# A change to a kernel

A Trainium2 kernel in raw Bass. Each change is traced through the code before it is run; then its result is given, and at the end why.

## The inputs

From the reference program:

~~~python
kernel_name = 'mk_early_fusion_embed_d1_tok_img768_r4_56ce98'
~~~

The reference program's inputs, by name, type and shape:

~~~text
x: float32 [8, 3, 96, 96]
x_txt: int32 [8, 128]
mask_BS_i1_0: int32 [8, 128]
L0_tok_conv_w: float32 [192, 3, 16, 16]
L0_tok_conv_b: float32 [192]
L0_tok_pos_table: float32 [1024, 192]
L0_txt_emb_word: float32 [8000, 192]
L0_txt_emb_pos: float32 [1024, 192]
L0_txt_emb_ln_s: float32 [192]
L0_txt_emb_ln_b: float32 [192]
L0_txt_Wq: float32 [4, 192, 192]
L0_txt_bq: float32 [4, 192]
L0_txt_Wk: float32 [4, 192, 192]
L0_txt_bk: float32 [4, 192]
L0_txt_Wv: float32 [4, 192, 192]
L0_txt_bv: float32 [4, 192]
L0_txt_Wo: float32 [4, 192, 192]
L0_txt_bo: float32 [4, 192]
L0_txt_ln1_s: float32 [4, 192]
L0_txt_ln1_b: float32 [4, 192]
L0_txt_W1: float32 [4, 192, 768]
L0_txt_b1: float32 [4, 768]
L0_txt_W2: float32 [4, 768, 192]
L0_txt_b2: float32 [4, 192]
L0_txt_ln2_s: float32 [4, 192]
L0_txt_ln2_b: float32 [4, 192]
L0_attn_w_q: float32 [192, 192]
L0_attn_w_k: float32 [192, 192]
L0_attn_w_v: float32 [192, 192]
L0_attn_w_o: float32 [192, 192]
L0_attn_b_o: float32 [192]
L0_ffn_in_weight: float32 [768, 192]
L0_ffn_in_bias: float32 [768]
L0_ffn_out_weight: float32 [768, 192]
~~~

## The kernel

This version passes the check below. Parts that the changes do not touch are left out, as marked.

~~~python
from contextlib import ExitStack
import numpy as np
import concourse.bass as bass
from concourse import mybir
F32 = mybir.dt.float32
F32R = mybir.dt.float32r
I32 = mybir.dt.int32
U32 = mybir.dt.uint32
ALU = mybir.AluOpType
ACT = mybir.ActivationFunctionType
AX_X = mybir.AxisListType.X
B, T, D, H, HD, L, FF = 8, 128, 192, 12, 16, 4, 768
IMG_SIDE, PATCH, CH = 96, 16, 3
NI = (IMG_SIDE // PATCH) ** 2
N = NI + T
NH = N // 2
# ... lines 17 to 25 left out
PAIRS = B // 2
STEPS = L * PAIRS
W = 64
# ... lines 29 to 31 left out
MASKED = -1e30
PADKEYS = W
# ... lines 34 to 38 left out
JR, JC = 3, 6
JT = 8
def program(nc, a_, out):
    ctx = ExitStack()
    with ctx:
        def sb(name, shape, dt=F32):
            return ctx.enter_context(nc.sbuf_tensor(name, shape, dt))
        def sem(name):
            return ctx.enter_context(nc.semaphore(name))
        def sems(name, n):
            return [sem(f"{name}{i}") for i in range(n)]
# ... lines 50 to 69 left out
        ids = sb("ids", [T, B], I32)
        ids_low = sb("ids_low", [T, B], I32)
        ids_up = sb("ids_up", [T, B], I32)
        rows = sb("rows", [T, B], I32)
        emb_pos = sb("emb_pos", [T, D])
        emb_ln = sb("emb_ln", [T, 2, D])
        e_stats = sb("e_stats", [T, B, 6])
        e_mv = sb("e_mv", [T, B, 2])
        e_var = sb("e_var", [T, B])
        e_rstd = sb("e_rstd", [T, B])
        mask0 = sb("mask0", [128, B, T])
        mask = sb("mask", [128, STEPS, 2, T])
# ... lines 82 to 84 left out
        hid = sb("hid", [128, STEPS + PAIRS, 2, D])
# ... lines 86 to 88 left out
        words = borrowed(4, B * D).rearrange("p (b d) -> p b d", b=B)
        patches = borrowed(8, PC * IT * IP).rearrange("p (c t) -> p c t", c=PC)
        conv_w = borrowed(13, PC * D).rearrange("p (c d) -> p c d", c=PC)
        key_mask = borrowed(16, B * T).bitcast(I32).rearrange("p (b t) -> p b t", b=B)
# ... lines 93 to 130 left out
        jpT = mask[:].rearrange("p s u t -> p (s u t)")[0:NH, 0:2 * H * N].rearrange("p (k h t) -> p k h t", k=2, h=H)
# ... lines 132 to 135 left out
        jaT = sb("jaT", [KD + 1, KT, PT])
        jz = sb("jz", [128, 3, D])
        jst = sb("jst", [128, 3, 6])
        jmv = sb("jmv", [128, 3, 2])
        jve = sb("jve", [128, 3])
        jrs = sb("jrs", [128, 3])
        jn = sb("jn", [128, 3, D])
        jx1T = sb("jx1T", [KD + 1, KT, PT])
        jf = sb("jf", [128, FC, PT])
        jout = sb("jout", [128, 3, D])
        TILES = ((0, 128, 0), (1, 128, T + IP), (2, IP, T))
        banks_s = ctx.enter_context(nc.psum_tensor("banks_s", [128, 4, 512], F32))
        banks_m = ctx.enter_context(nc.psum_tensor("banks_m", [128, 4, 512], F32))
        bank = [banks_s[:, i, :] for i in range(4)] + [banks_m[:, i, :] for i in range(4)]
        TXT = bank[4:8]
        def score_bank(i):
            return bank[(0, 1, 2, 3, 2, 3)[i]]
        def turned_bank(i):
            return bank[i % 2]
        weighed = banks_m[:, 2:4, :].rearrange("p b c -> p (b c)")
        IMG_AT = (0, 3)
        def up_at(y, c):
            return TXT[2] if c == 2 and isinstance(y, int) and y == STEPS - 1 else TXT[(3, 1, 0)[c]]
        def down_at(y):
            return TXT[2] if isinstance(y, int) and y >= STEPS - 2 else TXT[0]
        UP_IN = (5, 6, 7, 4)
        def words_in(q):
            return bank[7][:, 0:2 * D]
        def image_in(q):
            return bank[4 if q == 1 else 6][0:IP, 0:D]
# ... lines 166 to 172 stand in the diff
        ok_w = {n: sem(f"s_ok_{n}") for n in ("wqk", "wv", "wo", "ln1", "w1", "w2", "ln2")}
        s_sel = sem("s_head_selectors")
        s_ident, s_vset, s_pset = sem("s_ident"), sem("s_vector_constants"), sem("s_pool_constants")
        s_ids_step, s_rows = sem("s_ids_step"), sem("s_rows_ready")
        s_e = sems("s_embedding_step", 4)
        s_img_ps = sems("s_img_psum", 2)
        s_evar, s_erstd = sem("s_evar"), sem("s_erstd")
        s_mask0, s_band, s_mask_ok = sem("s_mask0"), sem("s_band"), sem("s_mask_ready")
        s_img = [sem(f"s_img_ready{i}") for i in range(2)]
        s_hid = sem("s_hid_ready")
        s_pair_in, s_hT_ps, s_hT = sem("s_pair_in"), sem("s_hT_psum"), sem("s_hT")
        s_qk_ps = sem("s_qk_psum")
        s_qk8, s_q4, s_k4 = sem("s_first_queries_and_keys"), sem("s_last_queries"), sem("s_last_keys")
        def half_qk(s, g):
            return 2 * s + g + 1
        def scored(s, g):
            return 2 * s + g + 1
        s_v_ps, s_va = sem("s_v_psum"), sem("s_va")
        s_score, s_masked, s_max, s_centred, s_prob, s_pT_ps, s_pT, s_pv = (sem(f"s_{n}") for n in (
            "score", "masked", "max", "centred", "prob", "pT_psum", "pT", "pv"))
        def group(s, i):
            return TS * s + i + 1
        s_ot, s_ob = sem("s_weighed_copied"), sem("s_weighed_turned_back")
        def both(s, n):
            return 2 * s + n + 1
        s_norm = sems("s_norm", 3)
        s_att, s_aT_ps, s_aT, s_wo_ps = sem("s_att"), sem("s_aT_psum"), sem("s_aT"), sem("s_wo_psum")
        s_z = sems("s_z", 2)
        s_st, s_mv, s_ve, s_rs = sems("s_stats", 2), sems("s_mean_var", 2), sems("s_var_eps", 2), sems("s_rstd", 2)
        s_scl = sems("s_scaled", 2)
        s_h1, s_h1b, s_h1T_ps, s_h1T = sem("s_h1"), sem("s_h1_with_bias"), sem("s_h1T_psum"), sem("s_h1T")
        s_up, s_gelu, s_down = sems("s_up_psum", 3), sems("s_gelu", 3), sem("s_down_psum")
        s_stored = sem("s_result_stored")
        x_st, x_mv, x_ve, x_rs, x_n, x_T_ps, x_T = (sem(f"x_{n}") for n in ("stats", "mean_var", "var_eps", "rstd", "norm", "T_ps", "T"))
        j_qv_ps, j_qv, j_k_ps, j_k, j_v_ps, j_va = (sem(f"j_{n}") for n in ("qv_ps", "qv", "k_ps", "k", "v_ps", "values"))
        j_score, j_max, j_prob_s, j_pT_ps, j_pT, j_pv = (sem(f"j_{n}") for n in ("score", "max", "prob", "pT_ps", "pT", "pv"))
        def nth(b, i):
            return JT * b + i + 1
        j_ot, j_ob, j_rden, j_att, j_aT_ps, j_aT, j_wo_ps = (sem(f"j_{n}") for n in ("ot", "ob", "rden", "att", "aT_ps", "aT", "wo_ps"))
        def third(q, t):
            return 3 * q + t + 1
        j_z, j_st, j_mv, j_ve, j_rs, j_n = (sem(f"j_{n}") for n in ("z", "stats", "mean_var", "var_eps", "rstd", "norm"))
        j_x1T_ps, j_x1T, j_up, j_gelu, j_down, j_out = (sem(f"j_{n}") for n in ("x1T_ps", "x1T", "up", "gelu", "down", "out"))
        block = ctx.enter_context(nc.Block())
        @block.sync
        def _(sp):
            sp.dma_start(ids[:], a_["ids"]).then_inc(s_ids, 16)
            sp.dma_start(emb_pos[:], a_["emb_pos"]).then_inc(s_embtab, 16)
            sp.dma_start(emb_ln[:], a_["emb_ln"].partition_broadcast(T)).then_inc(s_embtab, 16)
            sp.dma_start(ident[:], a_["ident"]).then_inc(s_ident, 16)
            sp.dma_start(low_rows[:], a_["low_rows"]).then_inc(s_ident, 16)
            weights = (("wqk", s_qk_ps), ("wv", s_v_ps), ("wo", s_wo_ps), ("ln1", s_h1b), ("w1", s_up[2]), ("w2", s_z[1]), ("ln2", s_hid))
            before = {"ln2": PAIRS, "w2": 1}
            each = {"wqk": 2}
            landings = {"wqk": 144, "wv": 32, "wo": 32, "ln1": 32, "w1": 32, "w2": 16, "ln2": 16}
            def load(name, l):
                if name == "w2":
                    sp.dma_start(w2[:], a_["w2"][bass.ds(l, 1)].rearrange("o (c p) d -> p (o c) d", p=128)).then_inc(dma_w[name], 16)
                elif name == "wqk":
                    for rows_, k in ((slice(0, KD), 0), (slice(0, KD), 1), (slice(KD, KD + 1), 1)):
                        once = a_["wqkv"][bass.ds(l, 1), rows_, k, 0:2 * QKP].rearrange("o p (n c d) -> (o p) n c d", n=2 * H, c=2)
                        for lo, n, at in ((0, H, 0), (H + 8, 4, D), (H, 8, D + 64)):
                            sp.dma_start(wqk[rows_, k, at:at + n * HD].rearrange("p (n d) -> p n d", n=n), once[:, lo:lo + n, 0, :]).then_inc(dma_w[name], 16)
                elif name in ("ln1", "ln2"):
                    src = a_[name][bass.ds(l, 1)].rearrange("o a d -> (o a) d").partition_broadcast(128)
                    sp.dma_start({"ln1": ln1, "ln2": ln2}[name][:], src).then_inc(dma_w[name], 16)
                    if name == "ln1":
                        sp.dma_start(b2[:], a_["b2"][bass.ds(l, 1), :].partition_broadcast(128).rearrange("p o d -> p (o d)")).then_inc(dma_w[name], 16)
                else:
                    dst = {"wv": wv, "wo": wo, "w1": w1}[name]
                    src = {"wv": a_["wqkv"][:, :, :, 2 * QKP:2 * QKP + D], "wo": a_["wo"], "w1": a_["w1"]}[name]
                    for rows_ in (slice(0, KD), slice(KD, KD + 1)):
                        sp.dma_start(dst[rows_], src[bass.ds(l, 1), rows_].rearrange("o p k d -> (o p) k d")).then_inc(dma_w[name], 16)
# ... lines 246 to 254 stand in the diff
            sp.dma_start(img_pos[:], a_["img_pos"]).then_inc(s_conv, 16)
            loaded("wqk", 0)
            loaded("wv", 0)
            for name, _ in weights[2:]:
                load(name, 0)
            for name, _ in weights[2:]:
                loaded(name, 0)
            sp.dma_start(jwqkv[:], a_["jwqkv"]).then_inc(s_jw, 16)
            for dst, name in ((jwo, "jwo"), (jw1, "jw1")):
                for rows_ in (slice(0, KD), slice(KD, KD + 1)):
                    sp.dma_start(dst[rows_], a_[name][rows_]).then_inc(s_jw, 16)
            sp.dma_start(jw2[:], a_["jw2"].rearrange("(c p) d -> p c d", p=128)).then_inc(s_jw, 16)
            for k in range(KT):
                for c, lo in ((0, 0), (1, 2 * D)):
                    sp.dma_start(jwqv[:, k, :, c, :], a_["jwqkv"][:, k, lo:lo + D].rearrange("p (h d) -> p h d", h=H)).then_inc(s_jw, 16)
            with sp.Fori(1, L) as l:
                for name, last_use in weights:
                    sp.wait_ge(last_use, PAIRS * each.get(name, 1) * l + before.get(name, 0))
                    load(name, l)
                    loaded(name, l)
            for q in range(PAIRS):
                for u in range(2):
                    sp.wait_ge(j_out, third(q, u))
                    sp.dma_start(out[2 * q + u, NI:N], jout[:, u, :]).then_inc(s_stored, 16)
                sp.wait_ge(j_out, third(q, 2))
                for u in range(2):
                    sp.dma_start(out[2 * q + u, 0:NI], jout[u * NI:(u + 1) * NI, 2, :]).then_inc(s_stored, 16)
            sp.wait_ge(s_stored, 64 * PAIRS)
        @block.gpsimd
        def _(pool):
            g = nc.gpsimd
            def gather(p):
                for b in (2 * p, 2 * p + 1):
                    g.indirect_dma_start(words[:, b, :], None, a_["emb_word"],
                                         bass.IndirectOffsetOnAxis(ap=rows[:, b:b + 1].bitcast(U32), axis=0)
                                         ).then_inc(s_words[p], 16)
# ... lines 291 to 303 left out
                pool.wait_ge(s_ve[which], done)
                g.tensor_tensor(rs[which][:], ve[which][:], neg_half[:, 0:2], ALU.pow).then_inc(s_rs[which], 1)
            def centre_steps(s, lo, hi):
                for i in range(lo, hi):
                    pool.wait_ge(s_max, group(s, i))
                    m = mx[:, i, :].unsqueeze(2).to_broadcast([128, R, T])
                    g.tensor_tensor(ps[i][:], ps[i][:], m, ALU.subtract).then_inc(s_centred, 1)
            def with_bias(y):
                pool.wait_ge(s_h1, y + 1)
                pool.wait_ge(ok_w["ln1"], y + 1)
                pool.wait_ge(s_z[1], y + 1)
                g.tensor_tensor(h1b[:], h1[:], b2[:].unsqueeze(1).to_broadcast([128, 2, D]), ALU.add).then_inc(s_h1b, 1)
            def step(s, first=False, second=False, last=False):
                centre_steps(s, 0, 4)
                if first:
                    e_rstd_of(2)
                if not first:
                    rstd(0, s)
                centre_steps(s, 4, TS)
                if first:
                    e_rstd_of(3)
                if not first:
                    with_bias(s - 1)
                if not first and not second:
                    rstd(1, s - 1)
                if not last and (not isinstance(s, int) or s + 2 < STEPS):
                    stage(s + 2)
            pool.wait_ge(s_rows, 1)
            gather(0)
            g.memset(eps[:, 0, :], EPS_TXT)
# ... lines 334 to 350 stand in the diff
            with pool.Fori(2, STEPS - 1) as s:
                step(s)
            step(STEPS - 1, last=True)
            def x_rstd(n):
                pool.wait_ge(x_mv, n + 1)
                g.tensor_tensor(xve[:], xmv[:, :, 1], eps[:, 1, :], ALU.add).then_inc(x_ve, 1)
                pool.wait_ge(x_ve, n + 1)
                g.tensor_tensor(xrs[:], xve[:], neg_half[:], ALU.pow).then_inc(x_rs, 1)
            def j_rstd(q, tiles=slice(0, 3), n=None):
                n = q + 1 if n is None else n
                pool.wait_ge(j_mv, n)
                g.tensor_tensor(jve[:, tiles], jmv[:, tiles, 1], eps[:, 1, tiles], ALU.add).then_inc(j_ve, 1)
                pool.wait_ge(j_ve, n)
                g.tensor_tensor(jrs[:, tiles], jve[:, tiles], neg_half[:, tiles], ALU.pow).then_inc(j_rs, 1)
            x_rstd(0)
            x_rstd(1)
            rstd(0, STEPS)
            with_bias(STEPS - 1)
            rstd(1, STEPS - 1)
            x_rstd(2)
            rstd(1, STEPS)
            j_rstd(0)
            x_rstd(3)
            j_rstd(1)
            j_rstd(2)
            j_rstd(LAST, slice(0, 1), LAST + 1)
            j_rstd(LAST, slice(1, 3), LAST + 2)
        @block.scalar
        def _(act):
            a = nc.scalar
            def first_queries_and_keys(s, first):
# ... lines 382 to 384 left out
                a.activation(q8[:], TXT[2][:, 0:2 * T].rearrange("p (u t) -> p u t", u=2), ACT.Copy)
                for j in range(2):
                    i = a.activation(k8[:, :, j, :], TXT[2][:, 2 * T:4 * T].rearrange("p (u t) -> p u t", u=2), ACT.Copy, scale=sel[:, j:j + 1])
                i.then_inc(s_qk8, 1)
            def last_queries(s, first):
# ... lines 390 to 392 left out
                a.activation(q4[:], TXT[2][0:64, 0:2 * T].rearrange("p (u t) -> p u t", u=2), ACT.Copy).then_inc(s_q4, 1)
            def values(s, first):
# ... lines 395 to 397 left out
                a.activation(va[:, :, :, 0:HD], TXT[1][:, 0:2 * D].rearrange("p (u h d) -> p u h d", u=2, h=H), ACT.Copy).then_inc(s_va, 1)
            def weighed_out(y, first):
                for n, (lo, hi) in enumerate(((0, 4), (4, TS))):
                    act.wait_ge(s_pv, both(y, n))
                    if n == 0 and not first:
                        act.wait_ge(s_ob, y)
                    a.activation(ot[:, lo:hi, :], weighed[:, lo * T:hi * T].rearrange("p (i t) -> p i t", t=T), ACT.Copy).then_inc(s_ot, 1)
            def transposed_attention(y, first):
                act.wait_ge(s_aT_ps, y + 1)
                if not first:
                    act.wait_ge(s_wo_ps, y)
                a.activation(aT[0:KD, :, :], TXT[1][0:KD, :].rearrange("p (k t) -> p k t", k=KT), ACT.Copy).then_inc(s_aT, 1)
            def gelu(y, c, first=False):
                act.wait_ge(s_up[c], y + 1)
                if c == 0 and not first:
                    act.wait_ge(s_down, y)
                a.activation(f[:, 2 * c:2 * c + 2, :], up_at(y, c).rearrange("p (c t) -> p c t", c=2), ACT.Gelu).then_inc(s_gelu[c], 1)
            def prob(s, i):
                act.wait_ge(s_centred, group(s, i))
                a.activation(ps[i][:], ps[i][:], ACT.Exp, scale=SCALE).then_inc(s_prob, 1)
            def prob_T(s, i, first):
                act.wait_ge(s_pT_ps, group(s, i))
                if not first:
                    act.wait_ge(s_pv, both(s - 1, 1))
                a.activation(pT[i][:].rearrange("p r t -> p (r t)"), turned_bank(i), ACT.Copy).then_inc(s_pT, 1)
            def step(s, first, second=False, last=False):
                if not first:
                    weighed_out(s - 1, second)
                values(s, first)
                prob(s, 0)
                prob(s, 1)
                if not first:
# ... lines 430 to 441 stand in the diff
                if not last:
                    last_queries(s + 1, False)
                prob(s, 5)
                if not first:
                    gelu(s - 1, 0, second)
                prob_T(s, 4, first)
                if not first:
                    gelu(s - 1, 1)
                prob_T(s, 5, first)
                if not first:
                    gelu(s - 1, 2)
# ... lines 453 to 466 stand in the diff
                step(s, False)
            step(STEPS - 1, False, last=True)
            weighed_out(STEPS - 1, False)
            def j_queries_and_values(n, half, at):
                act.wait_ge(j_qv_ps, 2 * n + half + 1)
                if n >= 2 and half == 0:
                    act.wait_ge(j_score, 4 * n - 4)
                    act.wait_ge(j_v_ps, 3 * n - 3)
                a.activation(jqv[n % 2].rearrange("p u (t c) -> p u t c", c=H)[:, :, :, JC * half:JC * half + JC],
                             bank[at][:, 0:JR * N].rearrange("p (u t c) -> p u t c", u=2, c=JC), ACT.Copy).then_inc(j_qv, 1)
            def j_keys(n, half, at):
                act.wait_ge(j_k_ps, 2 * n + half + 1)
                if n >= 2 and half == 0:
                    act.wait_ge(j_score, 4 * n - 4)
                a.activation(jk[n % 2].rearrange("p u (t c) -> p u t c", c=H)[:, :, :, JC * half:JC * half + JC],
                             bank[at][:, 0:JR * N].rearrange("p (u t c) -> p u t c", u=2, c=JC), ACT.Copy, scale=-SCALE).then_inc(j_k, 1)
            def j_values(n, third_, at):
                act.wait_ge(j_v_ps, third(n, third_))
                if n >= 2 and third_ == 0:
                    act.wait_ge(j_pv, 2 * n - 2)
                to = jva[n % 2][:].rearrange("p u k l r d -> p (u k l) r d")[:, 4 * third_:4 * third_ + 4, :, 0:HD]
                a.activation(to, bank[at][0:NH, :].rearrange("p (i r d) -> p i r d", i=4, r=R)[:, :, :, HD:STRIP], ACT.Copy).then_inc(j_va, 1)
            def j_prob(b, *tiles):
                for i in tiles:
                    r = i % 4
                    act.wait_ge(j_max, nth(b, i))
                    if b or i >= 4:
                        act.wait_ge(j_pT_ps, nth(b, i) - 4)
                    for l in range(JR):
                        m = a.activation(jps[r][:, l, :], bank[r][0:NH, l * N:(l + 1) * N], ACT.Exp, bias=jmx[:, i, l:l + 1], scale=-1.0)
                    m.then_inc(j_prob_s, 1)
            def j_prob_T(b, *tiles):
                if b:
                    act.wait_ge(j_pv, b)
                for i in tiles:
# ... lines 502 to 504 left out
                    a.activation(to, bank[r][0:NH, 0:JR * N].rearrange("p (l k t) -> p l k t", l=JR, k=2), ACT.Copy).then_inc(j_pT, 1)
            def j_weighed(b):
# ... lines 507 to 510 left out
                src = bank[0 if b == B - 1 else 4][:, 0:JR * N].rearrange("p (l t) -> p l t", l=JR)
                a.activation(jot[:, :, T + u * NI:T + (u + 1) * NI], src[:, :, 0:NI], ACT.Copy)
                a.activation(jot[:, :, u * (T + IP):u * (T + IP) + T], src[:, :, NI:N], ACT.Copy).then_inc(j_ot, 1)
            def j_transposed_attention(q):
# ... lines 515 to 517 left out
                a.activation(jaT[0:KD], banks_m[0:KD, 0:2, 0:PT], ACT.Copy).then_inc(j_aT, 1)
            def j_last_transposed_attention(g):
# ... lines 520 to 523 left out
                a.activation(jaT[0:KD, :, cols], bank[at][0:KD, 0:2 * n].rearrange("p (k t) -> p k t", k=KT), ACT.Copy).then_inc(j_aT, 1)
# ... lines 525 to 612 left out
            for p in range(1, PAIRS):
                j_even(p)
                j_odd(p)
            j_weighed(B - 1)
# ... lines 617 to 622 left out
        def _(dve):
# ... lines 624 to 626 left out
            dve.wait_ge(s_ids, 16)
            v.tensor_scalar(ids_low[:], ids[:], 0, VOCAB, ALU.is_lt, ALU.mult).then_inc(s_ids_step, 1)
            dve.wait_ge(s_ids_step, 1)
            v.tensor_tensor(ids_up[:], ids[:], ids_low[:], ALU.add).then_inc(s_ids_step, 1)
            dve.wait_ge(s_ids_step, 2)
            v.tensor_scalar(rows[:], ids_up[:], VOCAB - 1, 0, ALU.min, ALU.max).then_inc(s_rows, 1)
            v.memset(va[:, :, :, HD:VA], 1.0)
            v.memset(va[:, :, :, VA:STRIP], 0.0)
            for t_ in jva:
                v.memset(t_[:, :, :, :, :, HD:VA], 1.0)
                v.memset(t_[:, :, :, :, :, VA:STRIP], 0.0)
            v.memset(xmv[:], 1.0)
            v.memset(jmv[:], 1.0)
            for t_ in (hT, aT, h1T, jaT, jx1T):
                i = v.memset(t_[KD:KD + 1, :, :], 1.0)
            i.then_inc(s_vset, 1)
            def embed_sum(p):
                two = slice(2 * p, 2 * p + 2)
                dve.wait_ge(s_words[p], 32)
                v.tensor_tensor(words[:, two, :], words[:, two, :], emb_pos[:].unsqueeze(1).to_broadcast([T, 2, D]), ALU.add).then_inc(s_e[0], 1)
                dve.wait_ge(s_e[0], p + 1)
                for b in (2 * p, 2 * p + 1):
                    i = v.bn_stats(e_stats[:, b, :], words[:, b, :])
                i.then_inc(s_e[1], 1)
                dve.wait_ge(s_e[1], p + 1)
                for b in (2 * p, 2 * p + 1):
                    i = v.bn_aggr(e_mv[:, b, :], e_stats[:, b, :])
                i.then_inc(s_e[2], 1)
            def embed_norm(p):
                dve.wait_ge(s_e[2], p + 1)
                for b in (2 * p, 2 * p + 1):
                    i = v.scalar_tensor_tensor(words[:, b, :], words[:, b, :], e_mv[:, b, 0:1], emb_ln[:, 0, :], ALU.subtract, ALU.mult)
                i.then_inc(s_e[3], 1)
                dve.wait_ge(s_e[3], p + 1)
                dve.wait_ge(s_erstd, p + 1)
# ... lines 662 to 671 stand in the diff
                dve.wait_ge(s_hT_ps, s + 1)
                if not first:
                    dve.wait_ge(s_v_ps, s)
                v.tensor_copy(hT[0:KD, :, :], TXT[2][0:KD, :].rearrange("p (k t) -> p k t", k=KT)).then_inc(s_hT, 1)
            def last_keys(s, first):
                dve.wait_ge(s_qk_ps, half_qk(s, 1))
                if not first:
                    dve.wait_ge(s_score, scored(s - 1, 1))
                v.tensor_tensor(k4[:], TXT[2][64:128, 0:2 * T].rearrange("p (u t) -> p u t", u=2).unsqueeze(2).to_broadcast([64, 2, 2, T]),
                                sel[64:128, :].unsqueeze(1).unsqueeze(3).to_broadcast([64, 2, 2, T]), ALU.mult).then_inc(s_k4, 1)
            def mask_and_max(s, i, first):
                dve.wait_ge(s_score, scored(s, i // 4))
                if not first:
                    dve.wait_ge(s_pT_ps, group(s - 1, i))
                m = mask[:, bass.ds(s, 1), :, :].rearrange("p o u t -> p (o u) t").unsqueeze(2).to_broadcast([128, 2, 2, T])
                v.tensor_tensor(ps[i][:].rearrange("p (u j) t -> p u j t", u=2), score_bank(i).rearrange("p (u j t) -> p u j t", u=2, j=2),
                                m, ALU.add).then_inc(s_masked, 1)
                dve.wait_ge(s_masked, group(s, i))
                v.tensor_reduce(mx[:, i, :], ps[i][:], AX_X, ALU.max).then_inc(s_max, 1)
            def padded_keys(s):
                dve.wait_ge(s_max, group(s, TS - 1))
                v.tensor_scalar(pad_sum[:], mx[:], 0.5 * MASKED, float(PADKEYS), ALU.is_lt, ALU.mult).then_inc(s_norm[0], 1)
            def normalise(s, first):
                dve.wait_ge(s_norm[0], s + 1)
                dve.wait_ge(s_ob, s + 1)
                o = weighed[:, 0:TS * T].rearrange("p (i r d) -> p i r d", i=TS, r=R)
                v.tensor_tensor(den[:], o[:, :, :, HD], pad_sum[:], ALU.add).then_inc(s_norm[1], 1)
                dve.wait_ge(s_norm[1], s + 1)
                v.reciprocal(rden[:], den[:]).then_inc(s_norm[2], 1)
                dve.wait_ge(s_norm[2], s + 1)
                if not first:
                    dve.wait_ge(s_aT_ps, s)
                for u in range(2):
                    two = slice(2 * u, 2 * u + 2)
                    i = v.tensor_tensor(att[:, u, :].rearrange("p (i j d) -> p i j d", i=TS, j=2), o[:, :, two, 0:HD],
                                        rden[:, :, two].unsqueeze(3).to_broadcast([128, TS, 2, HD]), ALU.mult)
# ... lines 708 to 720 left out
            def centred_and_scaled(w, y, ln):
# ... lines 722 to 724 left out
                for u in range(2):
                    i = v.scalar_tensor_tensor(n_[:, u, :], z[:, u, :], mv[w][:, u, 0:1], ln[:, 0, :], ALU.subtract, ALU.mult)
                i.then_inc(s_scl[w], 1)
            def divided_and_shifted(w, y, ln, dst, done):
# ... lines 729 to 731 left out
                for u in range(2):
                    i = v.scalar_tensor_tensor(dst(u), n_[:, u, :], rs[w][:, u:u + 1], ln[:, 1, :], ALU.mult, ALU.add)
# ... lines 734 to 753 left out
            def second_norm(y):
                centred_and_scaled(1, y, ln2)
                divided_and_shifted(1, y, ln2, lambda u: hid[:, bass.ds(y + PAIRS, 1), u, :].rearrange("p o d -> p (o d)"), s_hid)
# ... lines 757 to 793 left out
            def joint_in(n, t):
                return hid[:, STEPS + n, t, :] if t < 2 else img[:, n, :]
            def x_stats(n):
                dve.wait_ge(s_hid, STEPS + n + 1)
                for t, rows_, _ in TILES:
                    i = v.bn_stats(xst[0:rows_, t, :], joint_in(n, t))
                i.then_inc(x_st, 1)
                dve.wait_ge(x_st, n + 1)
                v.memset(tick[:], 0.0)
                for t, rows_, _ in TILES:
                    i = v.bn_aggr(xmv[0:rows_, t, :], xst[0:rows_, t, :])
                i.then_inc(x_mv, 1)
            def x_apply(n):
                dve.wait_ge(x_mv, n + 1)
                dve.wait_ge(x_rs, n + 1)
                if n:
                    dve.wait_ge(x_T_ps, n)
                for t, rows_, _ in TILES:
                    i = v.tensor_scalar(xn[0:rows_, t, :], joint_in(n, t), xmv[0:rows_, t, 0:1], xrs[0:rows_, t:t + 1], ALU.subtract, ALU.mult)
                i.then_inc(x_n, 1)
            def xT_copy(n, at):
                dve.wait_ge(x_T_ps, n + 1)
                if n:
                    dve.wait_ge(j_k_ps, 2 * n)
                src = (banks_s if at < 4 else banks_m)[0:KD, at % 4:at % 4 + 2, :]
                v.tensor_copy(xT[:, :, :, 0:NI], src[:, :, T:T + IP].rearrange("p k (u t) -> p k u t", u=2))
                for u in range(2):
                    i = v.tensor_copy(xT[:, :, u, NI:N], src[:, :, u * (T + IP):u * (T + IP) + T])
                i.then_inc(x_T, 1)
            dve.wait_ge(s_ident, 32)
            v.tensor_scalar(sel[:, 0:1], low_rows[:], 1.0, None, ALU.add)
            v.tensor_scalar(sel[:, 1:2], low_rows[:], -1.0, None, ALU.mult).then_inc(s_sel, 1)
            hT_copy(0, True)
# ... lines 827 to 835 stand in the diff
            step(STEPS - 1, False, last=True)
            def j_largest(b, *tiles):
                for i in tiles:
                    dve.wait_ge(j_score, 2 * b + i // 4 + 1)
                    if b:
                        dve.wait_ge(j_prob_s, nth(b, i) - JT)
                    s_ = bank[i % 4][0:NH, 0:JR * N].rearrange("p (l t) -> p l t", l=JR)
                    v.tensor_reduce(jmx[:, i, :], s_, AX_X, ALU.min).then_inc(j_max, 1)
            def j_normalise(q, t):
                rows_ = TILES[t][1]
                dve.wait_ge(j_ob, third(q, t))
                at = (4, 5, 6)[t] if q < LAST else (4, 1, 2)[t]
                o = bank[at][0:rows_, 0:JR * 128].rearrange("p (l r d) -> p l r d", l=JR, r=R)
                v.reciprocal(jrden[0:rows_, t], o[:, :, :, HD]).then_inc(j_rden, 1)
                dve.wait_ge(j_rden, third(q, t))
                if t == 0 and q:
                    dve.wait_ge(j_aT_ps, q)
                v.tensor_tensor(jatt[0:rows_, t, :].rearrange("p (r l d) -> p l r d", r=R, l=JR), o[:, :, :, 0:HD],
                                jrden[0:rows_, t].unsqueeze(3).to_broadcast([rows_, JR, R, HD]), ALU.mult).then_inc(j_att, 1)
            def j_stats(tiles, n):
                dve.wait_ge(j_z, n)
                for t, rows_, _ in tiles:
                    i = v.bn_stats(jst[0:rows_, t, :], jz[0:rows_, t, :])
                i.then_inc(j_st, 1)
                dve.wait_ge(j_st, n)
                v.memset(tick[:], 0.0)
                for t, rows_, _ in tiles:
                    i = v.bn_aggr(jmv[0:rows_, t, :], jst[0:rows_, t, :])
                i.then_inc(j_mv, 1)
            def j_first_sum(q):
# ... lines 866 to 890 left out
            def j_last_norm(g):
# ... lines 892 to 894 left out
                for t, rows_, _ in GROUPS[g][1]:
                    i = v.tensor_scalar(jn[0:rows_, t, :], jz[0:rows_, t, :], jmv[0:rows_, t, 0:1], jrs[0:rows_, t:t + 1], ALU.subtract, ALU.mult)
# ... lines 897 to 909 left out
            def j_norm(q):
# ... lines 911 to 914 left out
                for t, rows_, _ in TILES:
                    i = v.tensor_scalar(jn[0:rows_, t, :], jz[0:rows_, t, :], jmv[0:rows_, t, 0:1], jrs[0:rows_, t:t + 1], ALU.subtract, ALU.mult)
# ... lines 917 to 973 left out
            def j_odd(p):
# ... lines 975 to 977 left out
                if p + 2 < PAIRS:
# ... lines 979 to 987 left out
            for p in range(1, PAIRS):
# ... lines 989 to 1000 left out
        def _(pe):
# ... lines 1002 to 1004 left out
            def embed_patches(c):
                if c == 0:
                    pe.wait_ge(s_conv, 64)
# ... lines 1008 to 1050 left out
            def score(s, g, first):
# ... lines 1052 to 1060 left out
                for u in range(2):
                    for r in range(2 if g else 4):
                        rows_ = slice(PADH * r, PADH * r + PADH)
# ... lines 1064 to 1066 left out
            def transpose_probs(s, i):
                pe.wait_ge(s_prob, group(s, i))
                if i >= 2:
                    pe.wait_ge(s_pT, group(s, i - 2))
                for r in range(R):
                    m = t.transpose(turned_bank(i)[:, r * T:(r + 1) * T], ps[i][:, r, :], ident[:])
                m.then_inc(s_pT_ps, 1)
# ... lines 1074 to 1112 left out
                transposed(h1, TXT[1], T, s_h1T_ps)
            def mlp_up(y, c):
                if c == 0:
                    pe.wait_ge(s_h1T, y + 1)
                    pe.wait_ge(ok_w["w1"], y + 1)
                if c == 2 and isinstance(y, int) and y == 0:
                    pe.wait_ge(s_img[0], 1)
                elif c == 2:
                    pe.wait_ge(s_z[1], y + 1)
                for q in range(2):
                    m = 2 * c + q
                    for k in range(KT):
                        i = t.matmul(up_at(y, c)[:, q * 2 * T:(q + 1) * 2 * T], w1[0:kdim(k), k, m * 128:(m + 1) * 128],
                                     h1T[0:kdim(k), k, :], start=(k == 0), stop=(k == 1))
                i.then_inc(s_up[c], 1)
            def mlp_down(y, u):
                if u == 0:
                    for c in range(3):
                        pe.wait_ge(s_gelu[c], y + 1)
                    pe.wait_ge(ok_w["w2"], y + 1)
                for c in range(FC):
                    i = t.matmul(down_at(y)[:, u * D:(u + 1) * D], f[:, c, u * T:(u + 1) * T], w2[:, c, :], start=(c == 0), stop=(c == FC - 1))
                if u == 1:
                    i.then_inc(s_down, 1)
            def step(s, first=False, second=False, last=False):
                y = None if first else s - 1
                z = None if first or second else s - 2
                score(s, 0, first)
                if y is not None:
                    weigh(y)
# ... lines 1143 to 1158 stand in the diff
                score(s, 1, first)
                if z is not None:
                    mlp_down(z, 1)
                transpose_probs(s, 2)
                transpose_probs(s, 3)
                if first:
                    embed_patches(2)
                    embed_patches(3)
                if y is not None:
                    mlp_in(y)
                if not last:
                    project_qk8(s + 1)
                if y is not None:
                    mlp_up(y, 0)
                if not last:
                    project_qk4(s + 1)
                transpose_probs(s, 4)
                if y is not None:
                    mlp_up(y, 1)
                transpose_probs(s, 5)
                if y is not None:
                    mlp_up(y, 2)
            project_in(0)
            project_qk8(0)
            project_qk4(0)
            step(0, first=True)
            step(1, second=True)
            with pe.Fori(2, STEPS - 1) as s:
                step(s)
            step(STEPS - 1, last=True)
            def in_transposed(src, at):
                for k in range(KT):
                    for t, rows_, lo in TILES:
                        i = t_.transpose(bank[at + k][0:KD, lo:lo + rows_], src[0:rows_, t, k * KD:(k + 1) * KD], ident[0:rows_, 0:rows_])
# ... lines 1193 to 1208 left out
            def j_turn_values(n, third_, at):
                pe.wait_ge(j_qv, 2 * n + 2)
                for i in range(4):
                    u, kl = (4 * third_ + i) // JC, (4 * third_ + i) % JC
                    lo = (kl % JR) * N + (kl // JR) * NH
                    m = t.transpose(bank[at][0:NH, i * 128:(i + 1) * 128], jqv[n % 2][:, u, lo:lo + NH], ident[:])
                m.then_inc(j_v_ps, 1)
            def j_scores(b, half):
# ... lines 1217 to 1223 left out
                for l in range(JR):
                    for r in range(R):
                        rows_ = slice(STRIP * r, STRIP * r + HD)
# ... lines 1227 to 1237 left out
            def j_weigh(b):
# ... lines 1239 to 1241 left out
                at = 0 if b == B - 1 else 4
# ... lines 1243 to 1248 left out
            def j_turn_back(q, t, at):
                _, rows_, lo = TILES[t]
                for l in range(JR):
                    m = t_.transpose(bank[at][0:rows_, l * 128:(l + 1) * 128], jot[:, l, lo:lo + rows_], ident[:])
# ... lines 1253 to 1256 left out
            def j_project_words(q):
                pe.wait_ge(j_aT, q + 1)
                for t, rows_, lo in TILES[0:2]:
                    for k in range(KT):
                        i = t_.matmul(bank[7][:, t * D:(t + 1) * D], jaT[0:kdim(k), k, lo:lo + rows_], jwo[0:kdim(k), k, :], start=(k == 0), stop=(k == 1))
                i.then_inc(j_wo_ps, 1)
            def j_project_image(q):
                _, rows_, lo = TILES[2]
                for k in range(KT):
                    i = t_.matmul(bank[6][0:IP, 0:D], jaT[0:kdim(k), k, lo:lo + rows_], jwo[0:kdim(k), k, :], start=(k == 0), stop=(k == 1))
# ... lines 1267 to 1278 left out
            def j_mlp_down(q, t):
                _, rows_, lo = TILES[t]
# ... lines 1281 to 1283 left out
                for c in range(FC):
                    i = t_.matmul(to, jf[:, c, lo:lo + rows_], jw2[:, c, :], start=(c == 0), stop=(c == FC - 1))
                if t:
                    i.then_inc(j_down, 1)
            def last_transposed(src, g, at):
                n = GROUPS[g][0].stop - GROUPS[g][0].start
                for k in range(KT):
                    for t, rows_, lo in GROUPS[g][1]:
                        lo = k * n + lo - GROUPS[g][0].start
                        i = t_.transpose(bank[at][0:KD, lo:lo + rows_], src[0:rows_, t, k * KD:(k + 1) * KD], ident[0:rows_, 0:rows_])
# ... lines 1294 to 1297 left out
            def j_last_project(g):
# ... lines 1299 to 1301 left out
                for n, (t, rows_, lo) in enumerate(GROUPS[g][1]):
                    for k in range(KT):
                        i = t_.matmul(bank[4][0:rows_, n * D:(n + 1) * D], jaT[0:kdim(k), k, lo:lo + rows_], jwo[0:kdim(k), k, :],
# ... lines 1305 to 1319 left out
            def j_last_down(t):
                _, rows_, lo = TILES[t]
                pe.wait_ge(j_gelu, 4 * LAST + (2 if t == 0 else 5))
                for c in range(FC):
                    i = t_.matmul(bank[(1, 2, 4)[t]][0:rows_, 0:D], jf[:, c, lo:lo + rows_], jw2[:, c, :], start=(c == 0), stop=(c == FC - 1))
# ... lines 1325 to 1341 left out
            for u in range(2):
                mlp_down(STEPS - 2, u)
# ... lines 1344 to 1380 left out
            for u in range(2):
                mlp_down(STEPS - 1, u)
# ... lines 1383 to 1470 left out
            for p in range(1, PAIRS):
                j_even(p)
                j_odd(p)
            j_weigh(B - 1)
            j_last_mlp_in(0)
            pe.wait_ge(j_ot, B)
# ... lines 1477 to 1489 left out
def kernel(**inputs):
# ... lines 1491 to 1493 left out
    def tiles(w, bias=None):
        o = np.zeros((KD + 1, KT, w.shape[1]), w.dtype)
        o[0:KD] = w.reshape(KT, KD, -1).transpose(1, 0, 2)
        if bias is not None:
# ... lines 1498 to 1507 left out
    arrays = {
        "ids": g["x_txt"].T,
        "mask": g["mask_BS_i1_0"],
        "ident": np.eye(128, dtype=np.float32),
        "low_rows": -(np.arange(128)[:, None] % PADH // HD).astype(np.float32),
        "patches": g["x"].reshape(B, CH, side, PATCH, side, PATCH).transpose(1, 3, 5, 0, 2, 4).reshape(PW, B * NI),
# ... lines 1514 to 1519 left out
        "wqkv": np.stack([np.concatenate([tiles(heads(txt("Wq")[l]), heads(txt("bq")[l])), tiles(heads(txt("Wk")[l]), heads(txt("bk")[l])),
                                          tiles(txt("Wv")[l], txt("bv")[l])], 2) for l in range(L)]),
        "wo": np.stack([tiles(txt("Wo")[l], txt("bo")[l]) for l in range(L)]),
        "w1": np.stack([tiles(txt("W1")[l], txt("b1")[l]) for l in range(L)]),
# ... lines 1524 to 1535 left out
    out = nc.dram_tensor("out", (B, N, D), F32, kind="ExternalOutput").ap()
# ... lines 1537 to 1539 left out
~~~

## The check

Each version is built for the chip and then run in the instruction-level simulator with its race detector on. The run must end, and the outputs must be finite and agree with the reference within bounds. A version can fail by a data race, a semaphore race, a deadlock, NaN or inf, wrong values, a read of memory that it has not written, or a refusal by the build. The simulator fills memory that was never written with NaN and refuses most reads of bytes that still belong to an earlier tile. The race detector takes semaphore waits and drains, with what follows from them, as order. Queue order serves between TensorE's matmuls and transposes, except in the row-tile case below; on another engine it does not order a compute instruction's write after an earlier compute instruction's read, whatever the distance. It also counts as data races, when nothing orders them, two engines on one PSUM bank and 32-partition quadrant, reads included; two matmuls from different row tiles of one tiling mode into one bank and quadrant; and two Pool instructions in which different Q7 cores both read or both write the same 16 partitions, the cores being counted from each operand's start partition. A wait on an engine's compute instruction covers its earlier compute instructions. Most reads of SBUF or PSUM bytes last written under another tensor's name are refused, padding included.

## Change 1, to the kernel above

~~~diff
--- before.py
+++ after.py
@@ -166,7 +166,8 @@
         LAST = PAIRS - 1
         GROUPS = ((slice(0, T), TILES[0:1]), (slice(T, PT), TILES[1:3]))
         LAST_UP = (((6, 0, 4), (7, 4, 2)), ((3, 0, 2), (0, 2, 2), (5, 4, 2)))
-        s_ids, s_embtab, s_mask, s_conv = (sem(f"s_{n}_loaded") for n in ("ids", "embtab", "mask", "conv"))
+        s_ids, s_embtab, s_conv = (sem(f"s_{n}_loaded") for n in ("ids", "embtab", "conv"))
+        s_mask = sems("s_mask_loaded", 2)
         s_jw = sem("s_joint_weights_loaded")
         s_words = sems("s_words_loaded", PAIRS)
         dma_w = {n: sem(f"s_dma_{n}") for n in ("wqk", "wv", "wo", "ln1", "w1", "w2", "ln2")}
@@ -246,9 +247,10 @@
             def loaded(name, l):
                 sp.wait_ge(dma_w[name], (l + 1) * landings[name])
                 sp.sem_inc(ok_w[name], PAIRS)
+            sp.dma_start(key_mask[:, 0:2, :], a_["mask"][0:2].partition_broadcast(128)).then_inc(s_mask[0], 16)
             load("wqk", 0)
             load("wv", 0)
-            sp.dma_start(key_mask, a_["mask"].partition_broadcast(128)).then_inc(s_mask, 16)
+            sp.dma_start(key_mask[:, 2:B, :], a_["mask"][2:B].partition_broadcast(128)).then_inc(s_mask[1], 16)
             sp.dma_start(patches, a_["patches"].rearrange("(c p) t -> p c t", p=128)).then_inc(s_conv, 16)
             sp.dma_start(conv_w, a_["conv_w"].rearrange("(c p) t -> p c t", p=128)).then_inc(s_conv, 16)
             sp.dma_start(conv_b[:], a_["conv_b"]).then_inc(s_conv, 16)
@@ -334,17 +336,20 @@
             g.memset(eps[:, 1, :], EPS_JOINT)
             g.memset(neg_half[:], -0.5).then_inc(s_pset, 1)
             gather(1)
+            def band(part, lo, hi):
+                pool.wait_ge(s_mask0, part + 1)
+                g.affine_select(out=mask0[:, lo:hi, :], in_=mask0[:, lo:hi, :], pattern=[[0, hi - lo], [-1, T]], compare_op=ALU.is_ge,
+                                fill=MASKED, base=W, channel_multiplier=1).then_inc(s_band, 1)
+                pool.wait_ge(s_band, 2 * part + 1)
+                g.affine_select(out=mask0[:, lo:hi, :], in_=mask0[:, lo:hi, :], pattern=[[0, hi - lo], [1, T]], compare_op=ALU.is_ge,
+                                fill=MASKED, base=W, channel_multiplier=-1).then_inc(s_band, 1)
+            band(0, 0, 2)
             pool.wait_ge(s_pset, 1)
             e_rstd_of(0)
-            pool.wait_ge(s_mask0, 1)
-            g.affine_select(out=mask0[:], in_=mask0[:], pattern=[[0, B], [-1, T]], compare_op=ALU.is_ge,
-                            fill=MASKED, base=W, channel_multiplier=1).then_inc(s_band, 1)
-            pool.wait_ge(s_band, 1)
-            g.affine_select(out=mask0[:], in_=mask0[:], pattern=[[0, B], [1, T]], compare_op=ALU.is_ge,
-                            fill=MASKED, base=W, channel_multiplier=-1).then_inc(s_band, 1)
+            gather(2)
             e_rstd_of(1)
-            gather(2)
             gather(3)
+            band(1, 2, B)
             stage(1)
             step(0, first=True)
             step(1, second=True)
@@ -430,12 +435,14 @@
                     transposed_attention(s - 1, second)
                 prob_T(s, 0, first)
                 prob_T(s, 1, first)
-                if first:
-                    masks(slice(1, L))
                 prob(s, 2)
                 prob(s, 3)
                 prob_T(s, 2, first)
                 prob_T(s, 3, first)
+                if first:
+                    act.wait_ge(s_band, 4)
+                    masks_of_steps(1, PAIRS)
+                    masks_of_layers(slice(1, L))
                 if not last:
                     first_queries_and_keys(s + 1, False)
                 prob(s, 4)
@@ -453,14 +460,16 @@
                     a.activation(table[:], ones_row[0:1, 0:1], ACT.Exp)
             act.wait_ge(s_z[1], 1)
             a.activation(table[:], ones_row[0:1, 0:1], ACT.Exp)
-            def masks(layers):
+            def masks_of_layers(layers):
                 rest = mask[:].rearrange("p (l q) u t -> p l (q u) t", l=L)[:, layers]
                 a.activation(rest, mask0[:].unsqueeze(1).to_broadcast([128, layers.stop - layers.start, B, T]), ACT.Copy).then_inc(s_mask_ok, 1)
+            def masks_of_steps(lo, hi):
+                a.activation(mask[:, lo:hi], mask0[:, 2 * lo:2 * hi, :].rearrange("p (q u) t -> p q u t", u=2), ACT.Copy).then_inc(s_mask_ok, 1)
+            act.wait_ge(s_band, 2)
+            masks_of_steps(0, 1)
             act.wait_ge(s_sel, 1)
             first_queries_and_keys(0, True)
             last_queries(0, True)
-            act.wait_ge(s_band, 2)
-            masks(slice(0, 1))
             step(0, True)
             step(1, False, second=True)
             with act.Fori(2, STEPS - 1) as s:
@@ -662,10 +671,12 @@
                 for b in (2 * p, 2 * p + 1):
                     i = v.scalar_tensor_tensor(hid[:, p, b % 2, :], words[:, b, :], e_rstd[:, b:b + 1], emb_ln[:, 1, :], ALU.mult, ALU.add)
                 i.then_inc(s_hid, 1)
+            def mask_of(part, lo, hi):
+                dve.wait_ge(s_mask[part], 16)
+                v.tensor_scalar(mask0[:, lo:hi, :], key_mask[:, lo:hi, :], 0, MASKED, ALU.is_le, ALU.mult).then_inc(s_mask0, 1)
+            mask_of(0, 0, 2)
             dve.wait_ge(s_embtab, 32)
             embed_sum(0)
-            dve.wait_ge(s_mask, 16)
-            v.tensor_scalar(mask0[:], key_mask, 0, MASKED, ALU.is_le, ALU.mult).then_inc(s_mask0, 1)
             embed_norm(0)
             embed_sum(1)
             def hT_copy(s, first):
@@ -827,9 +838,10 @@
             embed_norm(1)
             dve.wait_ge(s_sel, 1)
             last_keys(0, True)
+            mask_of(1, 2, B)
             dve.wait_ge(s_mask_ok, 1)
             step(0, True)
-            dve.wait_ge(s_mask_ok, 2)
+            dve.wait_ge(s_mask_ok, 3)
             step(1, False, second=True)
             with dve.Fori(2, STEPS - 1) as s:
                 step(s, False)
@@ -1143,16 +1155,16 @@
                 project_v(s, z is not None)
                 if y is not None:
                     turn_back(y)
-                transpose_probs(s, 0)
+                if z is not None:
+                    mlp_down(z, 0)
                 if y is not None:
                     transpose_attention(y)
+                transpose_probs(s, 0)
                 transpose_probs(s, 1)
                 if y is not None:
                     project_out(y)
                 if not last:
                     project_in(s + 1)
-                if z is not None:
-                    mlp_down(z, 0)
                 if first:
                     embed_patches(0)
                     embed_patches(1)
~~~

### Trace

1. The diff, in order.
 - `s_mask` becomes a list of two semaphores.
 - SP: the `key_mask` load splits into batches 0:2, issued before the `wqk` load, and 2:B after `wv`.
 - Pool: `band(part, lo, hi)` replaces the whole-tile `affine_select` pair. The part 0 call comes before the `s_pset` wait, `gather(2)` before `e_rstd_of(1)`, and part 1 after `gather(3)`.
 - ACT in step 0: `masks(slice(1, L))` becomes a wait on `s_band` 4, `masks_of_steps(1, PAIRS)` and `masks_of_layers(slice(1, L))`, placed after `prob_T(3)`.
 - ACT prologue: `masks_of_steps(0, 1)` comes before `first_queries_and_keys(0)`.
 - DVE: `mask_of(0, 0, 2)` comes before the `s_embtab` wait and `mask_of(1, 2, B)` after `last_keys(0)`. The step 1 wait is now `s_mask_ok` 3.
 - PE: `mlp_down(z, 0)` moves ahead of `transpose_attention(y)`, and `transpose_probs(s, 0)` moves behind it.

2. Mask loads. `a_["mask"][0:2].partition_broadcast(128)` is [128, 2, T], matching `key_mask[:, 0:2, :]`; the other is [128, 6, T]. Each has its own semaphore and the wait is for the full 16, so one DMA's early engine increments cannot fill the other's count. The DMA page's warning about shared semaphores is therefore met.

3. Is `key_mask` still intact when part 1 is read later? It starts at hid slot 16 and holds 1024 floats; at 384 floats a slot it ends in slot 18. `conv_w` starts at 13; PC = 768/128 = 6 gives 1152 floats, exactly three slots, ending at 16. `second_norm(y)` writes slot y + 4, so slot 16 waits for y = 12, far after `mask_of(1)`. The bytes are intact.

4. `mask0` by parts. DVE writes 0:2 and increments `s_mask0` to 1. Pool `band(0)` waits for 1, its first select sets `s_band` 1, it waits for 1, and the second sets 2. For part 1 the wait is `s_mask0` 2, the first select gives 3, the wait is `2*1+1` = 3, and the second gives 4. Patterns `[[0, 2], [-1, T]]` and `[[0, 6], [-1, T]]` do not depend on batch, so base W stays right. ACT may read 0:2 while DVE and Pool write 2:8; these columns are disjoint. All Pool operands start at partition 0, so each core keeps its own partitions.

5. `mask` coverage. `mask[:, 0:1]` comes from `mask0[:, 0:2]` as [128, 1, 2, T]. `mask[:, 1:4]` comes from `mask0[:, 2:8]` as [128, 3, 2, T]. The layer copy fills steps 4 to 15 as [128, 3, 8, T]. `s_mask_ok` runs 1, 2, 3: DVE step 0 needs 1, and step 1 needs 3 and reads only after all three copies. Both new functions are defined before `step(0, True)` runs, so their names resolve.

6. Can the prologue deadlock? DVE `mask_of(0)` waits only for its DMA, Pool `band(0)` for that, and ACT for `s_band` 2. Pool `e_rstd_of(0)` then serves `embed_norm(0)`. `mask_of(1)` needs `hT_copy(0)`, `embed_norm(1)` (Pool's `e_rstd_of(1)`, before `band(1)`) and `last_keys(0)` (PE's second projection, with ACT's first copies already free to run). Would PE's first projection need `stage(1)`, now behind `band(1)`? The bodies of `stage` and `project_in` are left out. If `stage(1)` takes pair 1, it needs `embed_norm(1)`, which follows `hT_copy(0)`; a projection depending on it would then have hung before the change. On that reading no cycle forms.

7. ACT in step 0. `prob(0, 2)` waits on `s_centred`, which Pool raises in `step(0)` after `band(1)`, so the `s_band` 4 wait is already met there. DVE's step 0 needs `s_mask_ok` 1 only.

8. `gather(2)` earlier. It reads `rows` after `s_rows`, writes `words` batches 4 and 5 and uses `s_words[2]`. Those floats lie in slot 6, while the embedding of pairs 0 and 1 writes only slots 0, 1, 4 and 5. Nothing touches them before `embed_sum(2)`.

9. `mlp_down(z, 0)` earlier, at s = 2 (z = 0). It waits for `s_gelu[0..2]` at 1 and `ok_w["w2"]` at 1. ACT issues `gelu(0, 2)` at the end of its step 1, needing only `mlp_up(0, 2)` from PE's step 1. At s = 6 (z = 4) it needs w2 of layer 1, whose load waits for `s_z[1]` at 5. PE's `mlp_up(4, 2)` in step 5 already waited for y + 1 = 5. The loads queued ahead of it need uses up to step 4. At s = 15, z = 13 uses TXT[0], not TXT[2]. No hang.

10. Bank of that write. TXT[0] earlier held `up_at(z, 2)`, whose reader is `gelu(z, 2)`, waited for. The older down result was read before `s_z[1]` reached z + 1, waited for by `mlp_up(z, 2)`. Could `project_out(y)` own TXT[0]? Its body is left out, but the old `mlp_down(z, 0)` followed it with no wait for its reader, so sharing would have raced before.

11. `transpose_probs(s, 0)` behind `transpose_attention(y)`: does this cycle? `s_att` needs `s_ob`, then `s_ot`, which is ACT's `weighed_out`, first in its step. ACT's order is `values`, `prob` 0, `prob` 1, `transposed_attention`, `prob_T` 0, and PE's new order agrees.

12. What did the moved wait cover? `transpose_probs(s, 0)` waits on `s_prob` group(s, 0), and `prob(s, 0)` comes after `values(s)` on ACT. So PE formerly knew that ACT had read TXT[1], where `values` reads the V projection, before `transpose_attention(y)` rewrote TXT[1]. In the new order the `s_att` chain reaches only `weighed_out(y)`, which precedes `values(s)`. The `s_gelu` waits are of the previous step. Safety now rests on a wait on `s_va` inside `transpose_attention`, whose body is among the left-out lines. The printed lines neither show nor exclude it, so no failure is established.

13. Later writes are better placed. `project_out` follows `s_aT`, which ACT raises after `values(s)`, and `project_in(s + 1)` follows it. `transpose_probs(s, 1)` keeps its `s_prob` wait.

14. Weighing. The mask split traces clean on counts, shapes and lifetimes, and the moved down projection has its bank and weight waits. The riskiest new access is `transpose_attention(y)` writing TXT[1] against ACT's `values(s)` read; its closing line would be an unseen `s_va` wait. If that is missing, the result is a PSUM data race from step 1 onward. With no fault in the printed lines, the forecast leans moderately to a pass, a data race being the alternative.

Verdict before the run: it passes the check (chance of passing: 60 in 100).

### Result

The version passed the check. It also gave the right result on a Trainium2 chip.

## Why change 1 passed

A near version failed with a semaphore race:

~~~text
SemaphoreRace: SP (I-69) increments semaphore 102:s_mask_loaded from 16 to 32 and is not ordered after DVE (I-1428)'s wait for it >= 16, which can be met by SP (I-57) (incremented it to 16) and also by this update: on hardware the wait may pass after either.
~~~

From that version to this one:

~~~diff
--- before.py
+++ after.py
@@ -167,5 +167,6 @@
         GROUPS = ((slice(0, T), TILES[0:1]), (slice(T, PT), TILES[1:3]))
         LAST_UP = (((6, 0, 4), (7, 4, 2)), ((3, 0, 2), (0, 2, 2), (5, 4, 2)))
-        s_ids, s_embtab, s_mask, s_conv = (sem(f"s_{n}_loaded") for n in ("ids", "embtab", "mask", "conv"))
+        s_ids, s_embtab, s_conv = (sem(f"s_{n}_loaded") for n in ("ids", "embtab", "conv"))
+        s_mask = sems("s_mask_loaded", 2)
         s_jw = sem("s_joint_weights_loaded")
         s_words = sems("s_words_loaded", PAIRS)
@@ -247,8 +248,8 @@
                 sp.wait_ge(dma_w[name], (l + 1) * landings[name])
                 sp.sem_inc(ok_w[name], PAIRS)
-            sp.dma_start(key_mask[:, 0:2, :], a_["mask"][0:2].partition_broadcast(128)).then_inc(s_mask, 16)
+            sp.dma_start(key_mask[:, 0:2, :], a_["mask"][0:2].partition_broadcast(128)).then_inc(s_mask[0], 16)
             load("wqk", 0)
             load("wv", 0)
-            sp.dma_start(key_mask[:, 2:B, :], a_["mask"][2:B].partition_broadcast(128)).then_inc(s_mask, 16)
+            sp.dma_start(key_mask[:, 2:B, :], a_["mask"][2:B].partition_broadcast(128)).then_inc(s_mask[1], 16)
             sp.dma_start(patches, a_["patches"].rearrange("(c p) t -> p c t", p=128)).then_inc(s_conv, 16)
             sp.dma_start(conv_w, a_["conv_w"].rearrange("(c p) t -> p c t", p=128)).then_inc(s_conv, 16)
@@ -346,8 +347,8 @@
             pool.wait_ge(s_pset, 1)
             e_rstd_of(0)
+            gather(2)
             e_rstd_of(1)
+            gather(3)
             band(1, 2, B)
-            gather(2)
-            gather(3)
             stage(1)
             step(0, first=True)
@@ -672,5 +673,5 @@
                 i.then_inc(s_hid, 1)
             def mask_of(part, lo, hi):
-                dve.wait_ge(s_mask, 16 * part + 16)
+                dve.wait_ge(s_mask[part], 16)
                 v.tensor_scalar(mask0[:, lo:hi, :], key_mask[:, lo:hi, :], 0, MASKED, ALU.is_le, ALU.mult).then_inc(s_mask0, 1)
             mask_of(0, 0, 2)
@@ -835,8 +836,8 @@
             v.tensor_scalar(sel[:, 1:2], low_rows[:], -1.0, None, ALU.mult).then_inc(s_sel, 1)
             hT_copy(0, True)
-            mask_of(1, 2, B)
             embed_norm(1)
             dve.wait_ge(s_sel, 1)
             last_keys(0, True)
+            mask_of(1, 2, B)
             dve.wait_ge(s_mask_ok, 1)
             step(0, True)
~~~

The easiest place to break is the split of the mask load in two. `mask_of(0, 0, 2)` must be released only by the load of batches 0:2, while SP issues the second load without waiting for DVE.

`s_mask = sems("s_mask_loaded", 2)`, the increments on `s_mask[0]` and `s_mask[1]`, and `dve.wait_ge(s_mask[part], 16)` secure this. Each semaphore receives one DMA's 16, so the wait has one producer.

The near version put both loads on one `s_mask` and waited for `16 * part + 16`, which is 16 for part 0. Its message says so: SP (I-57) brings the semaphore to 16, SP (I-69) raises it from 16 to 32, unordered after DVE (I-1428)'s wait for >= 16. That wait could pass on a mix of increments from both loads.

The deciding rule comes from the message and from the Trainium skill's DMA page: up to 16 DMA engines finish independently, so two DMAs in flight must not share a semaphore when a wait counts only the first one's increments. The 32 for part 1 needed both loads complete and was sound. The kernel before the change had one load on `s_mask`, so its wait for 16 had one producer. The near version's effect on a chip is not run; by that page stale mask words are possible.

The trace in hindsight. The forecast was right. Step 2 decided it: a semaphore for each load, and "one DMA's early engine increments cannot fill the other's count", exactly the near version's fault. The recount agrees: `key_mask` covers 1024 floats over slots 16 to 18, `s_band` runs 1 to 4, `s_mask_ok` runs 1 to 3, and the w2 load waits for 4 + 1 = 5. Step 6 (`stage`, `project_in`), step 10 (`project_out`) and step 12 (`transpose_attention`) rested on left-out lines. The pass settles for the checker that no cycle forms and that the `TXT[1]` rewrite is ordered after ACT's `values(s)` read; which line orders it is not printed. The fault that step 12 feared is not in the passing version.

To carry over. When one DMA load is split into several in flight at once, check that a wait for only some of the parts counts a semaphore that no other part increments, unless that increment is ordered after the wait or after the increments that the wait counted, because a partial cumulative count on a shared one can otherwise be met by the later load's increments.
